# A change to a kernel

A Trainium2 kernel in Tile for eight cores. Each change is traced through the code before it is run; then its result is given, and at the end why.

## The inputs

From the reference program:

~~~python
kernel_name = 'mk_macaron_d1_jaxref_r4_ecbefa'
_drawn_inputs = setup_float32
def setup_float32(seed: int=0):
    np.random.seed(seed)
    _w = jnp.asarray
    def _L0_attn_setup():
        import jax, jax.numpy as jnp
        import numpy as np
        EPS = 1.1920929e-07
        def _rms(x):
            return x * jax.lax.rsqrt(jnp.mean(x * x, axis=-1, keepdims=True) + EPS)
        key = jax.random.key(0)
        k0, k1, k2, k3 = jax.random.split(key, 4)
        B, S, D, DFF = (4, 512, 512, 2048)
        x = jax.random.normal(k0, (B, S, D), dtype=jnp.float32)
        w_qkv = jax.random.normal(k1, (3 * D, D), dtype=jnp.float32) * 0.02
        w_swiglu = jax.random.normal(k2, (2 * DFF, D), dtype=jnp.float32) * 0.02
        w_out = jax.random.normal(k3, (D, DFF), dtype=jnp.float32) * 0.02
        return {'x': x, 'w_qkv': w_qkv, 'w_swiglu': w_swiglu, 'w_out': w_out}
    _L0_attn_in = _L0_attn_setup()
    def _L0_ffn_setup():
        import jax, jax.numpy as jnp
        import numpy as np
        K = 2
        SCALING = 16.0 / 16.0
        key = jax.random.key(0)
        ks = jax.random.split(key, 7)
        B, T, D, O, E, R = (2, 1024, 512, 512, 8, 16)
        return {'x': jax.random.normal(ks[0], (B, T, D), dtype=jnp.float32), 'W': jax.random.normal(ks[1], (O, D), dtype=jnp.float32) * (1.0 / np.sqrt(D)), 'b': jax.random.normal(ks[2], (O,), dtype=jnp.float32) * 0.02, 'lora_A': jax.random.normal(ks[3], (E, R, D), dtype=jnp.float32) * (1.0 / np.sqrt(D)), 'lora_B': jax.random.normal(ks[4], (E, O, R), dtype=jnp.float32) * 0.02, 'gate_w': jax.random.normal(ks[5], (E, D), dtype=jnp.float32) * 0.02, 'gate_b': jax.random.normal(ks[6], (E,), dtype=jnp.float32) * 0.02}
    _L0_ffn_in = _L0_ffn_setup()
    _d = {'L0_attn_x': _L0_attn_in['x'], 'L0_attn_w_qkv': _L0_attn_in['w_qkv'], 'L0_attn_w_swiglu': _L0_attn_in['w_swiglu'], 'L0_attn_w_out': _L0_attn_in['w_out'], 'L0_ffn_W': _L0_ffn_in['W'], 'L0_ffn_b': _L0_ffn_in['b'], 'L0_ffn_lora_A': _L0_ffn_in['lora_A'], 'L0_ffn_lora_B': _L0_ffn_in['lora_B'], 'L0_ffn_gate_w': _L0_ffn_in['gate_w'], 'L0_ffn_gate_b': _L0_ffn_in['gate_b']}
    _x0 = _d['L0_attn_x']
    _d['L0_attn_x'] = jax.random.normal(jax.random.fold_in(jax.random.key(0), 1), (4, 1024, 512), dtype=_x0.dtype)
    del _x0
    return _d
def setup_float32(seed=0):
    import zlib
    import numpy as np
    out = dict(_drawn_inputs(seed))
    spreads = {}
    factors = {'L0_attn_w_qkv': 8.0,
     'L0_attn_w_swiglu': 8.0,
     'L0_attn_w_out': 8.0,
     'L0_ffn_b': 4.645,
     'L0_ffn_gate_b': 23.551}
    for name, (base, spread) in spreads.items():
        noise = np.random.default_rng([zlib.crc32(name.encode()), seed]).standard_normal(out[name].shape)
        drawn = base * np.exp(spread * noise) if base else spread * noise
        out[name] = jnp.asarray(drawn.astype(out[name].dtype))
    for name, factor in factors.items():
        out[name] = (out[name] * factor).astype(out[name].dtype)
    return out
def setup_inputs():
    return {k: jnp.asarray(v).astype(jnp.bfloat16) for k, v in setup_float32(0).items()}
~~~

## The kernel

This version passes the check below. Parts that the changes do not touch are left out, as marked.

~~~python
import struct
from concourse import mybir
import concourse.bass as bass
from concourse.libnrt import PhysicalAddress
from concourse.replica_groups import get_dma_mask_from_physical, logical_to_physical_core_id
BF = mybir.dt.bfloat16
F32 = mybir.dt.float32
U32 = mybir.dt.uint32
ACT = mybir.ActivationFunctionType
ALU = mybir.AluOpType
ENG = mybir.EngineType
ALL = ("core_a", "core_b", "hbm")
GROUPS = [list(range(8))]
LN_EPS = 1e-5
RMS_EPS = 1.1920929e-07
NTP = 3
W_EPS = 1e-6
EPS_HI = struct.unpack("<f", struct.pack("<I", (struct.unpack("<I", struct.pack("<f", W_EPS))[0] >> 16) << 16))[0]
EPS_LO = W_EPS - EPS_HI
def input_shard_spec():
    return {
        "L0_attn_x": (("core_a", "core_b"), "hbm", None),
        "L0_attn_w_qkv": (ALL, None),
        "L0_attn_w_swiglu": (ALL, None),
        "L0_attn_w_out": (None, ALL),
    }
AGE = 0.1
LATE = (0.2, 0.0)
class Sched:
    def __init__(self):
        self.free = {}
        self.procs = []
        self.events = {}
        self.pools = {}
    def spawn(self, gen, prio=0.0, t=0.0):
        p = {"gen": gen, "t": t, "prio": prio, "op": None}
        self.procs.append(p)
        self.step(p)
    def step(self, p):
        try:
            p["op"] = next(p["gen"])
        except StopIteration:
            self.procs.remove(p)
            return
        p["gen_now"] = p["t"]
    def run(self):
        while self.procs:
            best = None
            for p in list(self.procs):
# ... lines 50 to 65 left out
                if best is None or key < best[0]:
                    best = (key, p, start)
            assert best is not None, [p["op"][:2] for p in self.procs]
            _, p, start = best
            op = p["op"]
# ... lines 71 to 91 left out
def kernel(tc, ins, outs):
    nc = tc.nc
    out_rows = outs[0].rearrange("b s d -> (b s) d").rearrange("(r i p) d -> i p r d", r=8, i=4)
    pid = nc.vector.partition_id()
    S = Sched()
    S.pools = {"tp": [(0.0, i) for i in range(NTP)], "mm": [(0.0, i) for i in range(8 - NTP)], "ugt": [(0.0, i) for i in range(4)]}
    def PE(dur, fn, lat=0.2):
        return ("op", "PE", dur, lat, fn)
    def A(dur, fn, lat=0.2):
        return ("op", "A", dur, lat, fn)
    def D(dur, fn, lat=0.13):
        return ("op", "D", dur, lat, fn)
    def G(dur, fn, lat=0.1):
        return ("op", "G", dur, lat, fn)
    with tc.sbuf_pool(name="const", bufs=1) as cp, \
         tc.sbuf_pool(name="act", bufs=1) as ap, \
         tc.sbuf_pool(name="work", bufs=3) as wk, \
         tc.psum_pool(name="ps", bufs=1) as pp, \
         tc.manual_schedule(engines={ENG.PE, ENG.Activation, ENG.DVE, ENG.Pool, ENG.SP}):
        def ps_mm(name):
            return pp.tile([128, 512], F32, name=name, tag="mm", bufs=8)
        def ps_tp():
            return pp.tile([128, 512], F32, name="tp", tag="mm", bufs=8)[:].bitcast(BF)[:, 0:512]
        x_sb = cp.tile([128, 4, 512], BF, name="x_sb")
        x_src = ins["L0_attn_x"].rearrange("b s d -> (b s) d").rearrange("(i p) d -> p i d", p=128)
        qkv_nat = cp.tile([96, 2, 512], BF, name="qkv_nat")
        w_nat = cp.tile([128, 4, 512], BF, name="w_nat")
        a_nat = cp.tile([128, 512], BF, name="a_nat")
        g_nat = cp.tile([128, 512], BF, name="g_nat")
        b_nat = cp.tile([128, 4, 8, 16], BF, name="b_nat")
        bias_b = cp.tile([128, 512], BF, name="bias_b")
        gb_b = cp.tile([128, 8], BF, name="gb_b")
        sw_nat = cp.tile([128, 4, 512], BF, name="sw_nat")
        wo_nat = cp.tile([128, 4, 256], BF, name="wo_nat")
        row = lambda t: t.rearrange("(o d) -> o d", o=1)
        nc.sync.dma_start(out=x_sb[:, 0], in_=x_src[:, 0])
        nc.scalar.dma_start(out=qkv_nat[:], in_=ins["L0_attn_w_qkv"].rearrange("(n p) d -> p n d", p=96))
        nc.sync.dma_start(out=a_nat[:], in_=ins["L0_ffn_lora_A"].rearrange("e r d -> (e r) d"))
        warm = cp.tile([128, 512], BF, name="warm")
        nc.vector.memzero(warm[:])
        nc.vector.memzero(g_nat[:])
        nc.scalar.dma_start(out=g_nat[0:8, :], in_=ins["L0_ffn_gate_w"][:, :])
        nc.sync.dma_start(out=w_nat[:], in_=ins["L0_ffn_W"].rearrange("(n p) d -> p n d", p=128))
        nc.scalar.dma_start(out=gb_b[:], in_=row(ins["L0_ffn_gate_b"]).to_broadcast([128, 8]))
        nc.sync.dma_start(out=x_sb[:, 1:4], in_=x_src[:, 1:4])
        nc.scalar.dma_start(out=bias_b[:], in_=row(ins["L0_ffn_b"]).to_broadcast([128, 512]))
        for oc in range(4):
            nc.sync.dma_start(out=b_nat[:, oc], in_=ins["L0_ffn_lora_B"][:, oc * 128:(oc + 1) * 128, :].rearrange("e p r -> p e r"))
        nc.scalar.preload_act_table_set("natural_log_exp_and_others")
        c_ln = cp.tile([128, 1], F32, name="c_ln")
        c_lr = cp.tile([128, 1], F32, name="c_lr")
        nc.vector.memset(c_ln[:], LN_EPS)
        nc.vector.memset(c_lr[:], RMS_EPS * LN_EPS)
        ident = cp.tile([128, 128], BF, name="ident")
        nc.gpsimd.memset(ident[:], 0.0)
        nc.gpsimd.affine_select(out=ident[:], in_=ident[:], compare_op=ALU.not_equal, fill=1.0, base=0, pattern=[[-1, 128]], channel_multiplier=1)
        recv = cp.tile([128, 1024], BF, name="recv")
        nc.vector.memzero(recv[:])
        nc.vector.memset(recv[32:33, 0:512], EPS_HI)
        nc.vector.memset(recv[64:65, 0:512], EPS_LO)
        onecol = cp.tile([128, 256], BF, name="onecol")
        nc.vector.memzero(onecol[:])
        nc.vector.memset(onecol[:, 128:129], 1.0)
        mhalf = cp.tile([128, 2], F32, name="mhalf")
        nc.vector.memset(mhalf[:], -0.5)
        sel_all = cp.tile([128, 8, 4], F32, name="sel_all")
        nc.vector.memset(sel_all[:], 1.0)
        tri = cp.tile([128, 128], BF, name="tri")
        nc.vector.memset(tri[:], 1.0)
        iota = cp.tile([128, 8], F32, name="iota")
        nc.gpsimd.iota(iota[:], pattern=[[1, 8]], base=0, channel_multiplier=0, allow_small_or_imprecise_dtypes=True)
        nc.gpsimd.affine_select(out=tri[:], in_=tri[:], compare_op=ALU.is_ge, fill=0.0, base=0, pattern=[[1, 128]], channel_multiplier=-1)
        nc.gpsimd.affine_select(out=sel_all[:], in_=sel_all[:], compare_op=ALU.is_ge, fill=0.0, base=0, pattern=[[-8, 4], [0, 2], [0, 4]], channel_multiplier=1)
        nc.gpsimd.affine_select(out=sel_all[:], in_=sel_all[:], compare_op=ALU.is_ge, fill=0.0, base=-1, pattern=[[8, 4], [4, 2], [1, 4]], channel_multiplier=-1)
        for q in (32, 64):
            nc.gpsimd.memset(sel_all[q:q + 1], 1.0)
        sel = cp.tile([128, 4, 128], BF, name="sel")
        mcol = cp.tile([128, 128], BF, name="mcol")
        nc.gpsimd.memset(mcol[:], 1.0 / 1024)
        mcol2 = cp.tile([128, 128], BF, name="mcol2")
        nc.gpsimd.memset(mcol2[:], 1.0 / 512)
        hbias = cp.tile([128, 512], F32, name="hbias")
        qkvT = cp.tile([128, 4, 8, 192], BF, name="qkvT")
        swT = [cp.tile([128, 8, 4, 128], BF, name=f"swT{c}") for c in range(4)]
        woT = [cp.tile([128, 8, 512], BF, name=f"woT{j}") for j in range(2)]
        every = [ap.tile([128, 8, 512], BF, name=f"every{i}") for i in range(4)]
        cm = tc.collective(replica_groups=GROUPS, shared_outs=[qkvT[:], recv[0:32, :]] + [t[:] for t in swT + woT + every], sems=13)
        cc = cm.__enter__()
        sems = iter(cc.sems)
        def bcast(dst, src, pattern, shared):
            s = next(sems)
            inc = cc.remote_dma_broadcast_einops(dst, src, remote_sem=s, repeat=pattern)
            cc.wait_inc(s, inc, acquire=[shared])
        def to_rank0(i):
            parts = [(0, 4), (4, 8)] if i == 3 else [(0, 8)]
            ss = [next(sems) for _ in parts]
            for arm in tc.SwitchCoreId([ENG.Pool, ENG.SP], n=128):
                me = arm.logical
                rank = me % 8
                base = me - rank
                root = PhysicalAddress.from_phys(logical_to_physical_core_id(base))
                part = [n for n, (lo, hi) in enumerate(parts) if lo <= rank < hi][0]
                cc.remote_dma(every[i][:, rank], fin[i], remote_sem=ss[part], pid=root.pnc, routing_id=root.rid,
                              dma_engine_mask=get_dma_mask_from_physical(arm.pa.phys, root.phys))
                if rank == 0:
                    for s, (lo, hi) in zip(ss, parts):
                        n = sum(get_dma_mask_from_physical(logical_to_physical_core_id(base + k), root.phys).bit_count() for k in range(lo, hi))
                        cc.wait_inc(s, n, acquire=[every[i][:, lo:hi]])
                        nc.sync.dma_start(out=out_rows[i][:, lo:hi], in_=every[i][:, lo:hi])
        qkv_mine = cp.tile([128, 4, 192], BF, name="qkv_mine")
        WT = cp.tile([128, 4, 512], BF, name="WT")
        AG = cp.tile([128, 4, 136], BF, name="AG")
        BT = cp.tile([128, 512], BF, name="BT")
        x1 = ap.tile([128, 4, 512], F32, name="x1")
        x1b = ap.tile([128, 4, 512], BF, name="x1b")
        w_sb = ap.tile([128, 4, 512], BF, name="w_sb")
        wv_sb = ap.tile([128, 4, 512], BF, name="wv_sb")
        e1_sb = ap.tile([128, 4, 512], F32, name="e1_sb")
        xT1 = ap.tile([128, 4, 4, 128], BF, name="xT1")
        yT = xT1[:].rearrange("p a b t -> p a (b t)")
        tot = ap.tile([4, 1024], BF, name="tot")
        fin = [x_sb[:, i] for i in range(4)]
        qkvT_f = qkvT[:].rearrange("p c r f -> p c (r f)")
        V = {}
        def small(name, n=1, dt=F32):
            return wk.tile([128, n], dt, name=name, bufs=4)
        def copy_on(eng, dst, src, n=512):
            if eng == "A":
                return A(0.05 + n / 1200, lambda: nc.scalar.copy(dst, src))
            return D(0.065 + n / 1920, lambda: nc.vector.tensor_copy(dst, src))
        def p_qkv():
            cen = cp.tile([96, 2, 512], BF, name="qkv_cen")
            for n in range(2):
                st = wk.tile([96, 6], F32, name="qst")
                yield D(0.6, lambda: nc.vector.bn_stats(out=st[:], in_=qkv_nat[:, n]))
                mv = wk.tile([96, 2], F32, name="qmv")
                yield D(0.08, lambda: nc.vector.bn_aggr(out=mv[:], in_=st[:]))
                yield D(0.3, lambda: nc.vector.tensor_scalar(out=cen[:, n], in0=qkv_nat[:, n], scalar1=mv[:, 0:1], scalar2=None, op0=ALU.subtract))
            for h in range(2):
                yield ("alloc", "tp")
                pt = ps_tp()[:, 0:384].rearrange("p (c f) -> p c f", c=2)
                def tr():
                    for dc in range(2):
                        for n in range(2):
                            nc.tensor.transpose(pt[:, dc, n * 96:(n + 1) * 96], cen[:, n, (2 * h + dc) * 128:(2 * h + dc + 1) * 128], ident[0:96, 0:96])
                yield PE(0.26, tr)
                yield copy_on("AD"[h], qkv_mine[:, 2 * h:2 * h + 2], pt, 384)
                yield ("free", "tp")
            def late_loads():
                nc.vector.memset(sw_nat[:, 0, 0:1], 0.0)
                nc.vector.memset(wo_nat[:, 0, 0:1], 0.0)
                nc.sync.dma_start(out=sw_nat[:], in_=ins["L0_attn_w_swiglu"].rearrange("(n p) d -> p n d", p=128))
                nc.sync.dma_start(out=wo_nat[:], in_=ins["L0_attn_w_out"].rearrange("(n p) f -> p n f", p=128))
            yield G(0.1, lambda: bcast(qkvT[:], qkv_mine[:], "R p c f -> S p c R f", qkvT[:]), 0.0)
            yield ("spawn", p_load(late_loads), 0.0)
            yield ("spawn", p_arrive("qkvT", 6.2), 0.0)
        def p_load(fn):
            yield D(0.1, fn, 9.0)
            yield ("set", "sw_in")
        def p_arrive(ev, t):
            yield ("op", ev, 0.0, t, lambda: None)
            yield ("set", ev)
        def p_w():
            yield G(0.7, lambda: nc.gpsimd.tensor_scalar(out=hbias[:], in0=bias_b[:], scalar1=0.5, scalar2=None, op0=ALU.mult))
            yield ("set", "hbias")
        def p_WT(dc):
            yield ("alloc", "tp")
            pt = ps_tp()
            def tr():
                for oc in range(4):
                    nc.tensor.transpose(pt[:, oc * 128:(oc + 1) * 128], w_nat[:, oc, dc * 128:(dc + 1) * 128], ident[:])
            yield PE(0.25, tr)
            yield copy_on("AD"[dc % 2], WT[:, dc], pt)
            yield ("free", "tp")
            yield ("set", ("WT", dc))
        def p_AG():
            for lo, n, src in ((0, 128, a_nat), (128, 8, g_nat)):
                yield ("alloc", "tp")
                pt = ps_tp()[:, 0:4 * n].rearrange("p (c f) -> p c f", c=4)
                def tr():
                    for dc in range(4):
                        nc.tensor.transpose(pt[:, dc], src[:, dc * 128:(dc + 1) * 128], ident[:, 0:n])
                yield PE(0.28, tr)
                yield copy_on("D", AG[:, :, lo:lo + n], pt, 4 * n)
                yield ("free", "tp")
            yield ("set", "AG")
        def p_BT():
            yield ("alloc", "tp")
            pt = ps_tp()
            def tr():
                for oc in range(4):
                    nc.tensor.transpose(pt[:, oc * 128:(oc + 1) * 128], b_nat[:, oc].rearrange("p e r -> p (e r)"), ident[:])
            yield PE(0.26, tr)
            yield copy_on("A", BT[:], pt)
            yield ("free", "tp")
            yield ("set", "BT")
        PIECES = (("s", 0), ("o", 0), ("s", 1), ("o", 1), ("s", 2), ("s", 3))
        def p_big(n):
            kind, c = PIECES[n]
            yield ("wait", "sw_in")
            mine = cp.tile([128, 512], BF, name=f"mine_{kind}{c}")
            yield ("alloc", "tp")
            pt = ps_tp()
            def tr():
                for q in range(4):
                    src = sw_nat[:, c, q * 128:(q + 1) * 128] if kind == "s" else wo_nat[:, q, c * 128:(c + 1) * 128]
                    nc.tensor.transpose(pt[:, q * 128:(q + 1) * 128], src, ident[:])
            yield PE(0.26, tr)
            yield copy_on("AD"[n % 2], mine[:], pt)
            yield ("free", "tp")
            dst = swT[c][:].rearrange("p r c f -> p r (c f)") if kind == "s" else woT[c][:]
            sh = swT[c][:] if kind == "s" else woT[c][:]
            yield ("spawn", p_bigsend(n, dst, mine, sh), -0.5)
        def p_bigsend(n, dst, mine, sh):
            if n:
                yield ("wait", ("sent", n - 1))
            if n > 1:
                yield ("wait", "tot_sent")
            yield G(0.1, lambda: bcast(dst, mine[:], "R p f -> S p R f", sh))
            yield ("set", ("sent", n))
        def transpose4(src):
            pt = ps_tp()
            def tr():
                for dc in range(4):
                    nc.tensor.transpose(pt[:, dc * 128:(dc + 1) * 128], src[:, dc * 128:(dc + 1) * 128], ident[:])
            return pt, tr
        def ffn(key, src, resid, dst, first, srcdt):
# ... lines 319 to 331 left out
            h = wk.tile([128, 512], BF, name="h", bufs=2)
            yield D(0.32 if first else 0.46, lambda: nc.vector.tensor_scalar(out=h[:], in0=src, scalar1=mv[:, 0:1], scalar2=rs[:], op0=ALU.subtract, op1=ALU.mult))
            hT = wk.tile([128, 4, 128], BF, name="hT", bufs=3)
# ... lines 335 to 341 left out
            px = ps_mm("px")
            def mm1():
                for dc in range(4):
                    nc.tensor.matmul(px[:, 0:136], hT[:, dc], AG[:, dc], start=(dc == 0), stop=(dc == 3))
            yield PE(0.28, mm1)
            done = ("pb", key)
            def base():
                for dc in range(4):
                    yield ("wait", ("WT", dc))
                yield ("alloc", "mm")
                pb = ps_mm("pb")
                V[done] = pb
                def mm2():
                    for dc in range(4):
                        nc.tensor.matmul(pb[:], hT[:, dc], WT[:, dc], start=(dc == 0), stop=False)
                yield PE(1.05, mm2)
                yield ("set", done)
            yield ("spawn", base(), prio_of(key) + 0.01)
            lg, m8, i8, mk = small("lg", 8), small("m8", 8), small("i8", 8, U32), wk.tile([128, 2, 8], F32, name="mk", bufs=4)
# ... lines 361 to 373 left out
            xg = wk.tile([128, 8, 16], BF, name="xg", bufs=2)
# ... lines 375 to 382 left out
            xgT = wk.tile([128, 128], BF, name="xgT", bufs=2)
# ... lines 384 to 391 left out
        MP = 0.0
        BP = (0.0, 0.0, 0.1, 0.1, 0.1, 0.1)
        FP, KP, QP, YP = -0.2, 0.0, 0.2, -0.2
        Q2P = 0.0
        def prio_of(key):
            return FP + 0.05 * key
        def p_xb(i):
            yield ("wait", "hbias")
            yield G(1.1, lambda: nc.gpsimd.tensor_tensor(out=x1[:, i], in0=x_sb[:, i], in1=hbias[:], op=ALU.add))
            yield ("set", ("xb", i))
        def p_attn(i):
            yield from ffn(i, x_sb[:, i], x1[:, i], x1b[:, i], True, BF)
            yield ("spawn", p_kv(i), KP + 0.05 * i)
        def p_kv(i):
            mvd = wk.tile([128, 2], F32, name="mv2", bufs=4)
# ... lines 407 to 409 left out
            def stats():
                st = small("st", 6)
                yield D(0.6, lambda: nc.vector.bn_stats(out=st[:], in_=x1b[:, i]))
                yield D(0.08, lambda: nc.vector.bn_aggr(out=mvd[:], in_=st[:]))
                rl = small("rl")
                yield D(0.07, lambda: nc.vector.tensor_scalar(out=bv[:], in0=mvd[:, 1:2], scalar1=RMS_EPS * (1.0 + RMS_EPS), scalar2=RMS_EPS * RMS_EPS * LN_EPS, op0=ALU.mult, op1=ALU.add), 0.0)
                yield A(0.19, lambda: nc.scalar.activation(rl[:], mvd[:, 1:2], ACT.Ln, scale=1.0 + RMS_EPS, bias=c_lr[:]))
                yield A(0.1, lambda: nc.scalar.activation(sv[:], rl[:], ACT.Exp, scale=-0.5))
                yield ("set", ("sv", i))
                yield ("spawn", p_res(i), 2.0)
# ... lines 420 to 428 left out
            pk = ps_mm("pk")
            def mmk(dst, lo):
                for dc in range(4):
                    nc.tensor.matmul(dst[:], xT1[:, i, dc], qkvT_f[:, dc, lo:lo + 512], start=(dc == 0), stop=(dc == 3))
            yield PE(1.05, lambda: mmk(pk, 512))
            def vproc():
                yield ("alloc", "mm")
                pv = ps_mm("pv")
                V["pv", i] = pv
                yield PE(1.05, lambda: mmk(pv, 1024))
                yield ("set", ("pv", i))
            yield ("spawn", vproc(), KP + 0.05 * i)
            junk = wk.tile([128, 512], BF, name="junk", tag="junk", bufs=2)
            ssq, rl2, ck = small("ssq"), small("rl2"), small("ck")
            yield A(0.57, lambda: nc.scalar.activation(junk[:], pk[:], ACT.Square, accum_out=ssq[:]))
            yield ("wait", ("sv", i))
            yield A(0.19, lambda: nc.scalar.activation(rl2[:], ssq[:], ACT.Ln, scale=1.0 / 512, bias=bv[:]))
            yield A(0.1, lambda: nc.scalar.activation(ck[:], rl2[:], ACT.Exp, scale=-0.5))
            yield A(0.52, lambda: nc.scalar.activation(w_sb[:, i], pk[:], ACT.Exp, scale=ck[:]))
            yield ("free", "mm")
            yield ("wait", ("pv", i))
            yield D(0.66, lambda: nc.vector.scalar_tensor_tensor(out=wv_sb[:, i], in0=V["pv", i][:], scalar=sv[:], in1=w_sb[:, i], op0=ALU.mult, op1=ALU.mult))
            yield ("free", "mm")
            yield ("set", ("wv", i))
            yield ("spawn", p_q(i, bv), QP + 0.05 * i)
        def p_tots():
# ... lines 455 to 457 left out
            yield ("alloc", "mm")
            V["tot"] = [ps_mm("tot_w"), ps_mm("tot_wv")]
            for i in range(4):
                yield ("wait", ("wv", i))
                def tots():
                    lhs = onecol[:, 128 - i:256 - i]
                    nc.tensor.matmul(V["tot"][0][:], lhs, w_sb[:, i], start=(i == 0), stop=(i == 3))
                    nc.tensor.matmul(V["tot"][1][:], lhs, wv_sb[:, i], start=(i == 0), stop=(i == 3))
                yield PE(0.53, tots)
            yield ("set", ("tot", 3))
        def p_q(i, bv):
            yield ("alloc", "mm")
            pq = ps_mm("pq")
            def mmq():
                for dc in range(4):
                    nc.tensor.matmul(pq[:], xT1[:, i, dc], qkvT_f[:, dc, 0:512], start=(dc == 0), stop=(dc == 3))
            yield PE(1.05, mmq)
            yield ("set", ("qm", i))
            yield ("spawn", p_q2(i, bv, pq), Q2P)
        def p_q2(i, bv, pq):
            junk = wk.tile([128, 512], BF, name="junkq", tag="junk", bufs=2)
            ssq, rl2, cq, nq = small("ssqq"), small("rl2q"), small("cq"), small("nq")
            if i < 2:
                yield A(0.57, lambda: nc.scalar.activation(junk[:], pq[:], ACT.Square, accum_out=ssq[:]))
            else:
                st, mv = small("st", 6), small("mv", 2)
                yield D(0.6, lambda: nc.vector.bn_stats(out=st[:], in_=pq[:]))
                yield D(0.08, lambda: nc.vector.bn_aggr(out=mv[:], in_=st[:]))
                yield D(0.07, lambda: nc.vector.scalar_tensor_tensor(out=ssq[:], in0=mv[:, 0:1], scalar=mv[:, 0:1], in1=mv[:, 1:2], op0=ALU.mult, op1=ALU.add))
            yield A(0.19, lambda: nc.scalar.activation(rl2[:], ssq[:], ACT.Ln, scale=1.0 / 512 if i < 2 else 1.0, bias=bv[:]))
            yield A(0.1, lambda: nc.scalar.activation(cq[:], rl2[:], ACT.Exp, scale=-0.5))
            yield D(0.07, lambda: nc.vector.tensor_scalar(out=nq[:], in0=cq[:], scalar1=-1.0, scalar2=None, op0=ALU.mult))
            yield A(0.52, lambda: nc.scalar.activation(e1_sb[:, i], pq[:], ACT.Exp, scale=nq[:]))
            yield ("free", "mm")
            yield ("set", ("e1", i))
        def p_res(i):
            mvd = V["mv2", i]
            yield ("wait", "exchanged")
            ve, r = small("ve2"), small("rr")
            yield G(0.2, lambda: nc.gpsimd.tensor_scalar(out=ve[:], in0=mvd[:, 1:2], scalar1=LN_EPS, scalar2=None, op0=ALU.add))
            yield G(0.55, lambda: nc.gpsimd.tensor_tensor(out=r[:], in0=ve[:], in1=mhalf[:, 0:1], op=ALU.pow))
            h2 = wk.tile([128, 512], F32, name="h2", tag="tf", bufs=6)
            yield G(2.0, lambda: nc.gpsimd.tensor_scalar(out=h2[:], in0=x1b[:, i], scalar1=mvd[:, 0:1], scalar2=r[:], op0=ALU.subtract, op1=ALU.mult))
            yield G(1.2, lambda: nc.gpsimd.tensor_tensor(out=x1[:, i], in0=h2[:], in1=x1b[:, i], op=ALU.add))
            yield ("set", ("xr", i))
        def p_sent():
            yield ("op", "sent", 0.0, 0.1, lambda: None)
            yield ("set", "tot_sent")
        def p_exchange():
            yield ("wait", ("tot", 3))
            t = V["tot"]
            def half():
                yield D(0.6, lambda: nc.vector.tensor_copy(tot[:, 512:1024], t[1][0:4, :]))
                yield ("set", "totb")
# ... lines 512 to 520 left out
        def p_y(i):
# ... lines 522 to 528 left out
            yield ("alloc", pool)
            pw, pkv = ps_mm("pw"), ps_mm("pkv")
            def t1():
                nc.tensor.matmul(pw[:], tri[:], w_sb[:, i], start=True, stop=False)
                nc.tensor.matmul(pkv[:], tri[:], wv_sb[:, i], start=True, stop=False)
            yield PE(0.53, t1)
            yield ("set", ("ystart", i))
            yield ("wait", "recv")
            def t2():
                nc.tensor.matmul(pw[:], sel[:, i], recv[:, 0:512], start=False, stop=True)
                nc.tensor.matmul(pkv[:], sel[:, i], recv[:, 512:1024], start=False, stop=True)
            yield PE(0.53, t2)
            yield ("wait", ("e1", i))
            den = wk.tile([128, 512], F32, name="den", tag="tf", bufs=6)
            ld = wk.tile([128, 512], F32, name="ld", tag="tf", bufs=6)
            rc = wk.tile([128, 512], F32, name="rc", tag="tf", bufs=6)
            y = wk.tile([128, 512], BF, name="y", bufs=3)
            yield D(0.6, lambda: nc.vector.scalar_tensor_tensor(out=den[:], in0=e1_sb[:, i], scalar=1.0, in1=pw[:], op0=ALU.add, op1=ALU.mult))
            yield ("free", pool)
            yield A(0.52, lambda: nc.scalar.activation(ld[:], den[:], ACT.Ln))
            yield A(0.52, lambda: nc.scalar.activation(rc[:], ld[:], ACT.Exp, scale=-1.0))
            V["yexp"] = V.get("yexp", 0) + 1
            if V["yexp"] == 4:
                yield ("spawn", p_table(), 0.0)
            yield D(0.6, lambda: nc.vector.tensor_tensor(out=y[:], in0=pkv[:], in1=rc[:], op=ALU.mult))
            yield ("free", pool)
            yield ("spawn", p_yt(i, y), -0.3)
        def p_yt(i, y):
            yield ("alloc", "tp")
            pt, tr = transpose4(y)
            yield PE(0.26, tr)
            for j in range(4):
                yield ("wait", ("qm", j))
            yield copy_on("D", yT[:, :, i * 128:(i + 1) * 128], pt.rearrange("p (c t) -> p c t", c=4))
            yield ("free", "tp")
            yield ("set", ("yT", i))
        def p_table():
            yield A(1.28, lambda: nc.scalar.preload_act_table_set("silu_and_others"), 0.0)
            yield ("set", "silu")
        steps = [(c, r) for c in range(4) for r in range(4)]
        def p_swiglu():
            for t0, nt, need in ((0, 2, 1), (2, 1, 2), (3, 1, 3)):
# ... lines 571 to 574 left out
                for k in range(0, 16, m):
# ... lines 576 to 579 left out
                    yield ("alloc", "mm")
                    ug = ps_mm("ug")
                    ugv = ug[:].rearrange("p (s h t) -> p s h t", s=m, h=2)
                    def mms():
                        for j in range(m):
                            c, r = steps[k + j]
                            for h in range(2):
                                for dc in range(4):
                                    nc.tensor.matmul(ugv[:, j, h], swT[c][:, r + 4 * h, dc, :], yT[:, dc, t0 * 128:t0 * 128 + n], start=(dc == 0), stop=(dc == 3))
                    yield PE(1.07, mms)
                    yield ("spawn", p_glu(t0, nt, k, m, ugv, acc), 0.0)
        def p_glu(t0, nt, k, m, ugv, acc):
            n = nt * 128
            sg = wk.tile([128, 256], F32, name="sg")
            act = wk.tile([128, 256], BF, name="actv", bufs=4)
# ... lines 595 to 597 left out
            yield A(0.27, lambda: nc.scalar.activation(sgv, ugv[:, :, 1], ACT.Silu))
            yield D(0.33, lambda: nc.vector.tensor_tensor(out=actv, in0=ugv[:, :, 0], in1=sgv, op=ALU.mult))
            yield ("free", "mm")
            yield ("free", "ugt")
            if k:
                yield ("wait", ("out", t0, k - m))
            else:
                for t in range(nt):
                    yield ("alloc", "mm")
                    acc.append(ps_mm("acc"))
            def mms():
                for j in range(m):
                    c, r = steps[k + j]
                    for t in range(nt):
                        nc.tensor.matmul(acc[t][:], actv[:, j, t * 128:(t + 1) * 128], woT[c % 2][:, 2 * r + c // 2, :], start=(k + j == 0), stop=(k + j == 15))
            yield PE(0.53, mms)
            yield ("set", ("out", t0, k))
            if k + m == 16:
                for t in range(nt):
                    yield ("spawn", p_ffn2(t0 + t, acc[t]), prio2(t0 + t))
        W2 = w_nat
        AG2 = cp.tile([128, 4, 136], BF, name="AG2")
        mW = cp.tile([128, 512], F32, name="mW")
        mA = cp.tile([128, 136], F32, name="mA")
        def p_mean():
            for dc in range(4):
                yield ("wait", ("WT", dc))
            yield ("wait", "AG")
            yield ("wait", ("ystart", 1))
            yield ("alloc", "mm")
            pm = ps_mm("pm")
            def mean(dst, src, col):
                for dc in range(4):
                    nc.tensor.matmul(dst, col[:], src[:, dc], start=(dc == 0), stop=(dc == 3))
            yield PE(1.05, lambda: mean(pm[:], WT, mcol))
            yield copy_on("A", mW[:], pm[:])
            yield ("free", "mm")
            yield ("alloc", "mm")
            pa = ps_mm("pa")
            yield PE(0.3, lambda: mean(pa[:, 0:136], AG, mcol2))
            yield copy_on("A", mA[:], pa[:, 0:136], 136)
            yield ("free", "mm")
            yield ("set", "mean")
        def p_w2():
            yield ("wait", ("out", 0, 5))
            yield ("wait", "mean")
            for dc in range(4):
                yield D(0.6, lambda: nc.vector.scalar_tensor_tensor(out=W2[:, dc], in0=WT[:, dc], scalar=0.5, in1=mW[:], op0=ALU.mult, op1=ALU.subtract))
            yield D(0.6, lambda: nc.vector.scalar_tensor_tensor(out=AG2[:], in0=AG[:], scalar=1.0, in1=mA[:].unsqueeze(1).to_broadcast([128, 4, 136]), op0=ALU.mult, op1=ALU.subtract))
            yield ("set", "W2")
        def p_ffn2(i, acc):
            yield ("wait", ("xr", i))
            xb = wk.tile([128, 512], BF, name="xb2", bufs=2)
            x2 = wk.tile([128, 512], F32, name="x2", tag="tf", bufs=6)
            yield D(0.6, lambda: nc.vector.tensor_tensor(out=xb[:], in0=acc[:], in1=x1[:, i], op=ALU.add))
            rs, mv, ve, st = small("rs"), small("mv", 2), small("ve"), small("st", 6)
            def stat():
                yield D(0.6, lambda: nc.vector.bn_stats(out=st[:], in_=xb[:]))
                yield D(0.08, lambda: nc.vector.bn_aggr(out=mv[:], in_=st[:]))
                yield G(0.2, lambda: nc.gpsimd.tensor_scalar(out=ve[:], in0=mv[:, 1:2], scalar1=LN_EPS, scalar2=None, op0=ALU.add))
                yield G(0.55, lambda: nc.gpsimd.tensor_tensor(out=rs[:], in0=ve[:], in1=mhalf[:, 0:1], op=ALU.pow))
                yield ("set", ("rs", i))
            def late():
                yield D(0.6, lambda: nc.vector.tensor_tensor(out=x2[:], in0=acc[:], in1=x1[:, i], op=ALU.add))
                yield ("free", "mm")
                yield ("wait", ("rs", i))
                yield G(1.1, lambda: nc.gpsimd.tensor_tensor(out=x2[:], in0=x2[:], in1=hbias[:], op=ALU.add))
                yield ("set", ("x2", i))
            yield ("spawn", stat(), prio2(i))
            yield ("spawn", late(), prio2(i) + 0.05)
            hT = wk.tile([128, 4, 128], BF, name="hT", bufs=3)
            yield ("alloc", "tp")
            pt, tr = transpose4(xb)
            yield PE(0.26, tr)
            yield copy_on("A", hT[:], pt.rearrange("p (c t) -> p c t", c=4))
            yield ("free", "tp")
            yield ("wait", "W2")
            yield ("alloc", "mm")
            px = ps_mm("px")
            def mm1():
                for dc in range(4):
                    nc.tensor.matmul(px[:, 0:136], hT[:, dc], AG2[:, dc], start=(dc == 0), stop=(dc == 3))
            yield PE(0.28, mm1)
            def base():
                yield ("alloc", "mm")
                pb = ps_mm("pb")
                V["pb", i] = pb
                def mm2():
                    for dc in range(4):
                        nc.tensor.matmul(pb[:], hT[:, dc], W2[:, dc], start=(dc == 0), stop=False)
                yield PE(1.05, mm2)
                yield ("set", ("pb", i))
            yield ("spawn", base(), prio2(i))
            yield ("wait", ("rs", i))
            lg, m8, i8, mk = small("lg", 8), small("m8", 8), small("i8", 8, U32), wk.tile([128, 2, 8], F32, name="mk", bufs=4)
            e, d, mq, sq, gt = small("ge"), small("gd"), small("mq", 8), small("sq", 8), small("gt", 8)
            xg = wk.tile([128, 8, 16], BF, name="xg", bufs=2)
            yield D(0.08, lambda: nc.vector.scalar_tensor_tensor(out=lg[:], in0=px[:, 128:136], scalar=rs[:], in1=gb_b[:], op0=ALU.mult, op1=ALU.add))
            yield D(0.08, lambda: nc.vector.max(out=m8[:], in_=lg[:]))
            yield D(0.07, lambda: nc.vector.tensor_tensor(out=d[:], in0=m8[:, 0:1], in1=m8[:, 1:2], op=ALU.subtract), 0.0)
            yield D(0.08, lambda: nc.vector.max_index(out=i8[:], in_max=m8[:], in_values=lg[:]))
            yield A(0.1, lambda: nc.scalar.activation(e[:], d[:], ACT.Tanh, scale=0.5), 0.0)
            yield D(0.09, lambda: nc.vector.tensor_tensor(out=mk[:], in0=iota[:].unsqueeze(1).to_broadcast([128, 2, 8]), in1=i8[:, 0:2].unsqueeze(2).to_broadcast([128, 2, 8]), op=ALU.is_equal))
            yield D(0.07, lambda: nc.vector.tensor_tensor(out=mq[:], in0=mk[:, 0], in1=mk[:, 1], op=ALU.subtract), 0.0)
            yield D(0.07, lambda: nc.vector.tensor_tensor(out=sq[:], in0=mk[:, 0], in1=mk[:, 1], op=ALU.add))
            yield D(0.08, lambda: nc.vector.scalar_tensor_tensor(out=gt[:], in0=mq[:], scalar=e[:], in1=sq[:], op0=ALU.mult, op1=ALU.add))
            yield D(0.2, lambda: nc.vector.scalar_tensor_tensor(out=xg[:], in0=px[:, 0:128].rearrange("p (e r) -> p e r", e=8), scalar=0.25, in1=gt[:].unsqueeze(2).to_broadcast([128, 8, 16]), op0=ALU.mult, op1=ALU.mult))
            yield ("free", "mm")
            yield ("alloc", "tp")
            pg = ps_tp()
            yield PE(0.07, lambda: nc.tensor.transpose(pg[:, 0:128], xg[:].rearrange("p e r -> p (e r)"), ident[:]))
            xgT = wk.tile([128, 128], BF, name="xgT", bufs=2)
            yield copy_on("D", xgT[:], pg[:, 0:128], 128)
            yield ("free", "tp")
            yield ("wait", ("pb", i))
            pb = V["pb", i]
            yield PE(0.27, lambda: nc.tensor.matmul(pb[:], xgT[:], BT[:], start=False, stop=True))
            yield ("set", ("lora", i))
            yield ("wait", ("x2", i))
            yield D(0.6, lambda: nc.vector.scalar_tensor_tensor(out=fin[i], in0=pb[:], scalar=rs[:], in1=x2[:], op0=ALU.mult, op1=ALU.add))
            yield ("free", "mm")
            yield G(0.1, lambda: to_rank0(i))
            yield ("set", ("fin", i))
        def prio2(i):
            return (LATE[0], LATE[0], LATE[1], -0.3)[i] + 0.05 * i
        def p_warm():
            yield ("alloc", "mm")
            wt = ps_mm("warm")
            while S.free.get("PE", 0.0) < 12.0:
                yield PE(0.43 if S.free.get("PE", 0.0) < 6.2 else 0.21, lambda: nc.tensor.matmul(wt[:], warm[:, 0:128], warm[:], start=True, stop=True), 0.0)
            yield ("free", "mm")
        def p_warm2():
            yield ("wait", ("out", 3, 14))
            yield ("alloc", "mm")
            wt = ps_mm("warm2")
            for _ in range(40):
                if ("lora", 3) not in S.events:
                    yield PE(0.21, lambda: nc.tensor.matmul(wt[:], warm[:, 0:128], warm[:], start=True, stop=True), 0.0)
            yield ("free", "mm")
        S.spawn(p_warm2(), 0.3)
# ... lines 738 to 742 left out
        for dc in range(4):
# ... lines 744 to 750 left out
        for i in range(4):
            S.spawn(p_attn(i), prio_of(i), 4.3 if i == 0 else 8.6)
        def p_sel():
            yield D(0.4, lambda: nc.vector.tensor_copy(sel[:], sel_all[:, bass.ds(pid, 1), :].rearrange("p o i -> p (o i)").unsqueeze(2).to_broadcast([128, 4, 128])))
        S.spawn(p_sel(), 1.0, 5.0)
        S.spawn(p_tots(), -0.1, 0.0)
# ... lines 757 to 760 left out
        S.run()
        cm.__exit__(None, None, None)
~~~

## The check

Each version is built for the chip and then run in the instruction-level simulator with its race detector on. The run must end, and the outputs must be finite and agree with the reference within bounds. A version can fail by a data race, a semaphore race, a deadlock, NaN or inf, wrong values, a read of memory that it has not written, or a refusal by the build. The simulator fills memory that was never written with NaN and refuses most reads of bytes that still belong to an earlier tile. Tile gives a tile its slot at its first write; tiles of one tag take their slots in the order in which the code first writes them, while other ready work may be reordered; a deadlock over slots is found when the kernel is built.

## Change 1, to the kernel above

~~~diff
--- before.py
+++ after.py
@@ -183,16 +183,19 @@
             inc = cc.remote_dma_broadcast_einops(dst, src, remote_sem=s, repeat=pattern)
             cc.wait_inc(s, inc, acquire=[shared])
         def to_rank0(i):
-            parts = [(0, 4), (4, 8)] if i == 3 else [(0, 8)]
+            parts = [(1, 4), (4, 8)] if i == 3 else [(1, 8)]
             ss = [next(sems) for _ in parts]
             for arm in tc.SwitchCoreId([ENG.Pool, ENG.SP], n=128):
                 me = arm.logical
                 rank = me % 8
                 base = me - rank
                 root = PhysicalAddress.from_phys(logical_to_physical_core_id(base))
-                part = [n for n, (lo, hi) in enumerate(parts) if lo <= rank < hi][0]
-                cc.remote_dma(every[i][:, rank], fin[i], remote_sem=ss[part], pid=root.pnc, routing_id=root.rid,
-                              dma_engine_mask=get_dma_mask_from_physical(arm.pa.phys, root.phys))
+                part = [n for n, (lo, hi) in enumerate(parts) if rank < hi][0]
+                if rank == 0:
+                    nc.sync.dma_start(out=out_rows[i][:, 0], in_=fin[i])
+                else:
+                    cc.remote_dma(every[i][:, rank], fin[i], remote_sem=ss[part], pid=root.pnc, routing_id=root.rid,
+                                  dma_engine_mask=get_dma_mask_from_physical(arm.pa.phys, root.phys))
                 if rank == 0:
                     for s, (lo, hi) in zip(ss, parts):
                         n = sum(get_dma_mask_from_physical(logical_to_physical_core_id(base + k), root.phys).bit_count() for k in range(lo, hi))
@@ -654,10 +657,12 @@
             def stat():
                 yield D(0.6, lambda: nc.vector.bn_stats(out=st[:], in_=xb[:]))
                 yield D(0.08, lambda: nc.vector.bn_aggr(out=mv[:], in_=st[:]))
-                yield G(0.2, lambda: nc.gpsimd.tensor_scalar(out=ve[:], in0=mv[:, 1:2], scalar1=LN_EPS, scalar2=None, op0=ALU.add))
+                yield ("set", ("agg", i))
+                yield D(0.07, lambda: nc.vector.tensor_scalar(out=ve[:], in0=mv[:, 1:2], scalar1=LN_EPS, scalar2=None, op0=ALU.add))
                 yield G(0.55, lambda: nc.gpsimd.tensor_tensor(out=rs[:], in0=ve[:], in1=mhalf[:, 0:1], op=ALU.pow))
                 yield ("set", ("rs", i))
             def late():
+                yield ("wait", ("agg", i))
                 yield D(0.6, lambda: nc.vector.tensor_tensor(out=x2[:], in0=acc[:], in1=x1[:, i], op=ALU.add))
                 yield ("free", "mm")
                 yield ("wait", ("rs", i))
@@ -673,11 +678,23 @@
             yield ("free", "tp")
             yield ("wait", "W2")
             yield ("alloc", "mm")
-            px = ps_mm("px")
+            pl = ps_mm("pl")
             def mm1():
                 for dc in range(4):
-                    nc.tensor.matmul(px[:, 0:136], hT[:, dc], AG2[:, dc], start=(dc == 0), stop=(dc == 3))
-            yield PE(0.28, mm1)
+                    nc.tensor.matmul(pl[:, 0:8], hT[:, dc], AG2[:, dc, 128:136], start=(dc == 0), stop=(dc == 3))
+            yield PE(0.1, mm1)
+            xaT = wk.tile([128, 128], F32, name="xaT", bufs=2)
+            def lora_in():
+                yield ("alloc", "mm")
+                px = ps_mm("px")
+                def mm3():
+                    for dc in range(4):
+                        nc.tensor.matmul(px[:, 0:128], AG2[:, dc, 0:128], hT[:, dc], start=(dc == 0), stop=(dc == 3))
+                yield PE(0.27, mm3)
+                yield A(0.16, lambda: nc.scalar.activation(xaT[:], px[:, 0:128], ACT.Copy, scale=0.25))
+                yield ("free", "mm")
+                yield ("set", ("xaT", i))
+            yield ("spawn", lora_in(), prio2(i))
             def base():
                 yield ("alloc", "mm")
                 pb = ps_mm("pb")
@@ -690,24 +707,23 @@
             yield ("spawn", base(), prio2(i))
             yield ("wait", ("rs", i))
             lg, m8, i8, mk = small("lg", 8), small("m8", 8), small("i8", 8, U32), wk.tile([128, 2, 8], F32, name="mk", bufs=4)
-            e, d, mq, sq, gt = small("ge"), small("gd"), small("mq", 8), small("sq", 8), small("gt", 8)
-            xg = wk.tile([128, 8, 16], BF, name="xg", bufs=2)
-            yield D(0.08, lambda: nc.vector.scalar_tensor_tensor(out=lg[:], in0=px[:, 128:136], scalar=rs[:], in1=gb_b[:], op0=ALU.mult, op1=ALU.add))
+            nb, t2, gt = small("nb"), small("t2", 2), small("gt", 8, BF)
+            gg = wk.tile([128, 2, 8], F32, name="gg2", bufs=4)
+            yield D(0.08, lambda: nc.vector.scalar_tensor_tensor(out=lg[:], in0=pl[:, 0:8], scalar=rs[:], in1=gb_b[:], op0=ALU.mult, op1=ALU.add))
+            yield ("free", "mm")
             yield D(0.08, lambda: nc.vector.max(out=m8[:], in_=lg[:]))
-            yield D(0.07, lambda: nc.vector.tensor_tensor(out=d[:], in0=m8[:, 0:1], in1=m8[:, 1:2], op=ALU.subtract), 0.0)
-            yield D(0.08, lambda: nc.vector.max_index(out=i8[:], in_max=m8[:], in_values=lg[:]))
-            yield A(0.1, lambda: nc.scalar.activation(e[:], d[:], ACT.Tanh, scale=0.5), 0.0)
+            yield D(0.08, lambda: nc.vector.max_index(out=i8[:], in_max=m8[:], in_values=lg[:]), 0.0)
+            yield D(0.07, lambda: nc.vector.tensor_scalar(out=nb[:], in0=m8[:, 0:1], scalar1=m8[:, 1:2], scalar2=-0.5, op0=ALU.add, op1=ALU.mult))
+            yield A(0.1, lambda: nc.scalar.activation(t2[:], m8[:, 0:2], ACT.Tanh, bias=nb[:]), 0.0)
             yield D(0.09, lambda: nc.vector.tensor_tensor(out=mk[:], in0=iota[:].unsqueeze(1).to_broadcast([128, 2, 8]), in1=i8[:, 0:2].unsqueeze(2).to_broadcast([128, 2, 8]), op=ALU.is_equal))
-            yield D(0.07, lambda: nc.vector.tensor_tensor(out=mq[:], in0=mk[:, 0], in1=mk[:, 1], op=ALU.subtract), 0.0)
-            yield D(0.07, lambda: nc.vector.tensor_tensor(out=sq[:], in0=mk[:, 0], in1=mk[:, 1], op=ALU.add))
-            yield D(0.08, lambda: nc.vector.scalar_tensor_tensor(out=gt[:], in0=mq[:], scalar=e[:], in1=sq[:], op0=ALU.mult, op1=ALU.add))
-            yield D(0.2, lambda: nc.vector.scalar_tensor_tensor(out=xg[:], in0=px[:, 0:128].rearrange("p (e r) -> p e r", e=8), scalar=0.25, in1=gt[:].unsqueeze(2).to_broadcast([128, 8, 16]), op0=ALU.mult, op1=ALU.mult))
-            yield ("free", "mm")
+            yield D(0.09, lambda: nc.vector.scalar_tensor_tensor(out=gg[:], in0=t2[:].unsqueeze(2).to_broadcast([128, 2, 8]), scalar=1.0, in1=mk[:], op0=ALU.add, op1=ALU.mult))
+            yield D(0.07, lambda: nc.vector.tensor_tensor(out=gt[:], in0=gg[:, 0], in1=gg[:, 1], op=ALU.add))
             yield ("alloc", "tp")
             pg = ps_tp()
-            yield PE(0.07, lambda: nc.tensor.transpose(pg[:, 0:128], xg[:].rearrange("p e r -> p (e r)"), ident[:]))
+            yield PE(0.07, lambda: nc.tensor.transpose(pg[:, 0:128], gt[:].unsqueeze(2).to_broadcast([128, 8, 16]), ident[:]))
+            yield ("wait", ("xaT", i))
             xgT = wk.tile([128, 128], BF, name="xgT", bufs=2)
-            yield copy_on("D", xgT[:], pg[:, 0:128], 128)
+            yield D(0.2, lambda: nc.vector.tensor_tensor(out=xgT[:], in0=pg[:, 0:128], in1=xaT[:], op=ALU.mult))
             yield ("free", "tp")
             yield ("wait", ("pb", i))
             pb = V["pb", i]
~~~

### Trace

1. Hunks in order.
 - `to_rank0`: `parts` starts at 1. Rank 0 stores `fin[i]` to `out_rows[i][:, 0]` on the SP queue instead of a remote DMA to itself. It touches `every[i]`, `ss` and the counts `n`.
 - `stat`/`late`: `ve` moves from Pool to DVE. A new event `("agg", i)` gates the write of `x2`.
 - `p_ffn2`, first matmul: `px` splits into `pl` (gate, 8 columns) and a transposed `px` in `lora_in`, each with its own "mm" slot. New tile `xaT` [128,128] F32, bufs 2.
 - `p_ffn2`, gating: `e, d, mq, sq, xg` go. `nb, t2, gg` come, `gt` becomes BF, the transpose takes a broadcast of `gt`, and `xgT` is a product.

2. `to_rank0`, counts. Take i=0: `parts = [(1, 8)]`. Rank 0 has `part` = 0, unused in its arm; ranks 1 to 7 get `part` 0 and add to `ss[0]`. The wait sums mask bits for k in 1..7, which are exactly the seven senders. For i=3, ranks 1-3 take `ss[0]` with sum over 1..3, and 4-7 take `ss[1]` with sum over 4..7. Each wait equals its increments. Semaphores taken: qkvT, recv and six pieces make 8, plus 1+1+1+2 = 13 = `sems=13`, unchanged.

3. Is any slab of the output now unwritten or read unwritten? Rank 0 stores index 0 from `fin[i]` [128,512] BF to `out_rows[i][:, 0]` [128,512], and the other store covers `lo:hi` = 1:8, or 1:4 and 4:8. Together they cover 0..7 once. `every[i][:, 0]` is neither written nor read on rank 0.

4. Does the new SP store race with the DVE write of `fin[i]`? The DVE `scalar_tensor_tensor(out=fin[i], ...)` is traced before `to_rank0`, and the store names the same tile `x_sb`, so the tracked read-after-write dependency gives SP its wait. The switch already includes `ENG.SP`. No printed line writes `x_sb[:, i]` afterwards. The store and the later `every` store touch disjoint DRAM.

5. `ve` on DVE: `tensor_scalar` over `mv[:, 1:2]`, SBUF F32, with an immediate add; legal. Pool's `pow` then reads `ve` across engines through a tracked dependency. `late` waits for `("agg", i)`, set by `stat` after `bn_aggr`; `stat` has no wait before that, so the event always comes. `acc` is still freed after the `x2` add, its last reader.

6. PSUM slots: `S.pools` gives "mm" 5 and "tp" 3, against 8 banks in tag "mm". Can the extra allocation lock up the Python scheduler? `pl` is freed after `lg`, which needs only `rs` from `stat`, with no slot. The `px` of `lora_in` is freed after one ScalarE op. `pb` waits for `xaT`, hence for a `px` slot. Worst holding: pb0..pb3 are 4 and the fifth serves `px`. With `acc` 3 and `warm2` present: pb0, pb1, pb2, acc3, warm2 are 5, but acc3 goes after `("agg", 3)` and warm2 ends after at most 40 trips. `ug` slots go after Silu and the product. Some slot always comes back.

7. Each `free` follows the last reader of its bank: `pl` by `lg`, `px` by the Copy, `pg` by `xgT`. The groups lie in separate tiles, so the start flag in one bank clears nothing of another.

8. Matmul shapes. `pl[:, 0:8]`: stationary `hT[:, dc]` [128,128], moving `AG2[:, dc, 128:136]`, the gate columns as laid down by `p_AG` (lo=128, n=8). `px[:, 0:128]`: stationary `AG2[:, dc, 0:128]`, moving `hT[:, dc]`, giving rows (e r) and columns t, the transpose of the old product. dc=0 starts, dc=1,2 accumulate, dc=3 stops. `AG2` is written before `("set", "W2")`, and `W2` is awaited before both.

9. Gate algebra. `nb` = -(m0+m1)/2, so `t2` = tanh(m0+nb), tanh(m1+nb) = tanh(d/2), -tanh(d/2). `gg` = (t2+1)*mk, and `gt` = mk0(1+e) + mk1(1-e), which equals the old `mq*e + sq`. The 0.25 moved to the Copy's `scale=0.25`. No factor is lost. `gt` rounds to BF where `xg` rounded before, and `xgT` rounds as well; the added relative error is a BF ulp on the LoRA term only.

10. Transpose operand: `gt[:].unsqueeze(2).to_broadcast([128, 8, 16])` repeats gate e over 16 columns, e outer, matching "(e r)". Input, identity and `pg` are all BF, and the output run is 128 elements of unit step from a word boundary, safe for the pairwise writes the Trainium skill describes for 2-byte transposes. Is a two-dimensional free pattern with step 0 legal for TensorE? The skill's operand is a start address with step/count pairs, so step 0 is encodable. Whether the builder compares `in_.shape[1]` with the output's partitions is not shown; that stays a residual risk.

11. `xgT`: one PSUM input `pg`, one SBUF input `xaT`, within the one-PSUM-input rule. `("wait", ("xaT", i))` precedes its trace. `nb` mixes a pointer scalar and an immediate; legal. Tanh was used here before, and Copy is in every table set.

12. Tag `xaT`, bufs 2: could ScalarE be stuck at a write of xaT2 ahead of Tanh 0, which xgT0 needs? Tiles 0 and 1 enter after the first swiglu pass; tile 2 enters only after `("out", 2, ...)` reaches 16, eight further steps of about 1.6 µs each. The scheduler also ages waiting work, though its key is left out. Such an inversion needs tile 0 starved for that whole span; unlikely, not closed by a printed line.

13. Space. The printed const tiles and `every` sum to about 142144 B per partition; the other act tiles are 34816, giving 176960. Work: tf 12288, y 3072, xb2 2048, hT 3072, h 2048, junk 2048, sg 3072, actv 2048, xg 512, xgT 512 = 30720, giving 207680. Small tiles at 32-byte padding add about 3650 and const smalls about 130, so about 211460 of 212992 (208 KiB). Growth: xaT 1024, nb 128, t2 128, gg2 256 = 1536; ge, gd, mq, sq return up to 512 if the left-out `ffn` lines do not use them. Left: about 1536.

14. That is a thin margin: growth 1024 to 1536 against about 1536 less any unseen small tiles of `ffn` and `p_exchange`. The total cannot be closed from the printed lines, and the skill gives the usable size only as approximately 208 KiB. The suspicion stays open without being a proven overflow.

15. Weighing: ordering, counts, algebra and slots close. The riskiest new access is the SP read of `fin[i]` in rank 0's arm, closed by the traced DVE write before `to_rank0`. The open points are build matters, SBUF space first and the broadcast transpose second. The forecast is a pass, with a build refusal as the main alternative.

Verdict before the run: it passes the check (chance of passing: 66 in 100).

### Result

The version was refused by the build.

~~~text
AssertionError: matmul: the stationary operand (lhsT) lowers to [[8, 128], [1, 8], [0, 16]], which must be a [K, M] pattern with exactly one free dimension (got 3 dims including the partition dim); slice or rearrange lhsT so its free dims merge (the compiler back end: "RHS AP can only have one free dimension")
~~~

## Trying a fix

The message refuses a stationary operand that lowers to [[8, 128], [1, 8], [0, 16]]: 128 partitions, then eight gates at step 1, then sixteen repeats at step 0. That is `gt[:].unsqueeze(2).to_broadcast([128, 8, 16])` in the `nc.tensor.transpose` of `p_ffn2`, which the change put where a merged `xg` stood. Steps 1 and 0 cannot merge, since one step would have to repeat each gate 16 times and then advance, so lhsT keeps two free dimensions and only one is allowed. The repair can supply the 128 repeated values in memory. DVE accepts broadcast inputs, so its last add can write them directly. Tile `xg` of [128, 8, 16] BF is still printed in `ffn` with two buffers, so its tag serves again. The other printed transposes take plain slices or contiguous merges.

~~~diff
--- before.py
+++ after.py
@@ -708,5 +708,6 @@
             yield ("wait", ("rs", i))
             lg, m8, i8, mk = small("lg", 8), small("m8", 8), small("i8", 8, U32), wk.tile([128, 2, 8], F32, name="mk", bufs=4)
-            nb, t2, gt = small("nb"), small("t2", 2), small("gt", 8, BF)
+            nb, t2 = small("nb"), small("t2", 2)
+            xg = wk.tile([128, 8, 16], BF, name="xg", bufs=2)
             gg = wk.tile([128, 2, 8], F32, name="gg2", bufs=4)
             yield D(0.08, lambda: nc.vector.scalar_tensor_tensor(out=lg[:], in0=pl[:, 0:8], scalar=rs[:], in1=gb_b[:], op0=ALU.mult, op1=ALU.add))
@@ -718,8 +719,8 @@
             yield D(0.09, lambda: nc.vector.tensor_tensor(out=mk[:], in0=iota[:].unsqueeze(1).to_broadcast([128, 2, 8]), in1=i8[:, 0:2].unsqueeze(2).to_broadcast([128, 2, 8]), op=ALU.is_equal))
             yield D(0.09, lambda: nc.vector.scalar_tensor_tensor(out=gg[:], in0=t2[:].unsqueeze(2).to_broadcast([128, 2, 8]), scalar=1.0, in1=mk[:], op0=ALU.add, op1=ALU.mult))
-            yield D(0.07, lambda: nc.vector.tensor_tensor(out=gt[:], in0=gg[:, 0], in1=gg[:, 1], op=ALU.add))
+            yield D(0.2, lambda: nc.vector.tensor_tensor(out=xg[:], in0=gg[:, 0].unsqueeze(2).to_broadcast([128, 8, 16]), in1=gg[:, 1].unsqueeze(2).to_broadcast([128, 8, 16]), op=ALU.add))
             yield ("alloc", "tp")
             pg = ps_tp()
-            yield PE(0.07, lambda: nc.tensor.transpose(pg[:, 0:128], gt[:].unsqueeze(2).to_broadcast([128, 8, 16]), ident[:]))
+            yield PE(0.07, lambda: nc.tensor.transpose(pg[:, 0:128], xg[:].rearrange("p e r -> p (e r)"), ident[:]))
             yield ("wait", ("xaT", i))
             xgT = wk.tile([128, 128], BF, name="xgT", bufs=2)
~~~

The add writes 128 dense BF values, each gate sixteen times with e outer, and the merged view of `xg` has one free dimension, as in the version that passed. The values are those of the old `gt` broadcast. The tag `xg` already holds its two buffers, so no space is added for it. The refusal came before the space total and the slot order were judged, so `xaT` may still overflow or block. A pass is the likelier end. Chance of passing: 77 in 100.

The patched version was refused by the build.

~~~text
ValueError: Not enough space for pool "work" with 35.0625 kb per partition, max_allocated=0 in MemoryType.SB. There was 34.90625 kb per partition left
Pool allocated at kernel.py:108
~~~

### A second try, on top of the first

The first try's fault is gone: no stationary operand is refused, and the space shortage it hid now shows. Pool "work" needs 35.0625 kb per partition, 35904 B, and 34.90625 kb, 35744 B, are left, so 160 B are missing. The earlier tile `xg` kept its printed tag and shape and should add nothing. The growth comes from the change's own tiles: `xaT`, 128 F32 values in two buffers, takes 1024 B; `gg2` takes 64 B four times, 256 B; `nb` and `t2` add padded small slots. A repair has to return at least 160 B. `xaT` in BF returns 512 B and keeps both buffers, whereas halving `gg2` returns only 128 B, and one buffer of `xaT` would tighten the slot order. Its reader already rounds the product to BF in `xgT`.

~~~diff
--- before.py
+++ after.py
@@ -684,5 +684,5 @@
                     nc.tensor.matmul(pl[:, 0:8], hT[:, dc], AG2[:, dc, 128:136], start=(dc == 0), stop=(dc == 3))
             yield PE(0.1, mm1)
-            xaT = wk.tile([128, 128], F32, name="xaT", bufs=2)
+            xaT = wk.tile([128, 128], BF, name="xaT", bufs=2)
             def lora_in():
                 yield ("alloc", "mm")
~~~

The pool falls from 35904 B to 35392 B against 35744 B, which leaves 352 B. ScalarE writes BF to SBUF freely, and DVE multiplies BF `pg` by BF `xaT` as it did with F32. One more BF rounding enters the LoRA term alone, small beside the base product. What remains open is the slot order of `xaT` over two buffers and the value bounds, both judged only after the build's space test; a pass is expected. Chance of passing: 83 in 100.

The patched version passed the check.

The run confirms that both edits together build, keep the values within bounds and bring no deadlock or race; the patched version was not run on a chip. The patch cures both refusals and adds no explicit wait. It does tighten one slot order: `xg` has two buffers where the small `gt` had four, so a third write of `xg` waits for the transpose that reads the first. It gives up the broadcast read by the transpose and the F32 precision of `xaT`, so the LoRA term has one more BF rounding. The `xaT` edit was never tried without the `xg` edit.

## Why change 1 failed

The rule that decides the case comes from the message: a stationary operand may have exactly one free dimension. The Trainium skill's TensorE page gives a transpose as `out = in.T @ identity`, so the data is that operand. Two free dimensions merge only if the outer step equals inner step times inner count. Before the change the operand was `xg[:].rearrange("p e r -> p (e r)")`, whose steps and counts [16, 8] and [1, 16] merge.

The second fault was space: the tiles of all SBUF pools open together must fit the usable bytes of a partition. The repair of the first fault did not bring it in. `xg` reuses a tag that `ffn` still holds at the same size, and dropping the small `gt` can only reduce the pool. The failing version therefore needed at least as much and would not have fitted either.

On a chip. The build refuses this version, so no program exists and nothing reaches a chip.

The trace in hindsight. Step 10 went wrong. It quoted the right operand and asked whether "a two-dimensional free pattern with step 0" is legal, then relied on "step 0 is encodable". The general operand encoding was taken as sufficient for a stationary operand. Its doubt was about `in_.shape[1]`, not the number of free dimensions. Writing out the step/count pairs would have shown that they cannot merge. The transposes of `xg` and `b_nat[:, oc]`, both flattened by `rearrange` first, point the same way.

Steps 13 to 15 were right to rank space first among the open points, and the forecast should have weighed it more. Step 13's total for the work pool, 30720 + 3650 + 1536 = 35906 B, is within 2 B of what the build reported after the first try. Its other totals, 176960 and about 130, leave 35902 B of 212992, while the build had 35744 B. The margin was thus about 158 B smaller than the printed tiles suggested. The estimated margin after the growth was only between about zero and 512 B, before any unseen tile. The patched version fits because `xaT` is stored in BF. Step 15 also says that the slots close, although step 12 had left the slot order of `xaT` "not closed by a printed line". The last run found no deadlock in the patched version, but the trace had not shown that.

To carry over. When a change hands TensorE a broadcast or rearranged view as the stationary operand, including the data of a transpose, write out its step/count pairs and check that the free dimensions merge into one; a step-0 inner dimension under a step-1 outer one does not. When the counted growth uses up the counted free space, expect a refusal for space, since unseen tiles can only add to the total.
